# A change to a kernel

A Trainium2 kernel in raw Bass. Each change is traced through the code before it is run; then its result is given, and at the end why.

## The inputs

The reference program's inputs, by name, type and shape:

~~~text
x: float32 [16, 128, 256]
ctx_2048: float32 [16, 128, 256]
mask_BxSx4224_bf0: bool [16, 128, 528]
L0_xattn_wq: float32 [256, 256]
L0_xattn_wk: float32 [256, 256]
L0_xattn_wv: float32 [256, 256]
L0_xattn_wo: float32 [256, 256]
L0_ffn_wa: float32 [256, 16]
L0_ffn_rg: float32 [16, 256, 128]
L0_ffn_rgb: float32 [16, 128]
L0_ffn_rw1: float32 [16, 256, 128]
L0_ffn_rb1: float32 [16, 128]
L0_ffn_rw2: float32 [16, 128, 256]
L0_ffn_rb2: float32 [16, 256]
L0_ffn_sg: float32 [2, 256, 128]
L0_ffn_sgb: float32 [2, 128]
L0_ffn_sw1: float32 [2, 256, 128]
L0_ffn_sb1: float32 [2, 128]
L0_ffn_sw2: float32 [2, 128, 256]
L0_ffn_sb2: float32 [2, 256]
L1_xattn_Wq: float32 [128, 128]
L1_xattn_bq: float32 [128]
L1_xattn_Wk: float32 [32, 128]
L1_xattn_bk: float32 [32]
L1_xattn_Wv: float32 [32, 128]
L1_xattn_bv: float32 [32]
L1_xattn_Wo: float32 [128, 128]
L1_xattn_bo: float32 [128]
L1_ffn_W_up: float32 [1024, 256]
L1_ffn_W_gate: float32 [1024, 256]
L1_ffn_W_down: float32 [256, 1024]
~~~

## The kernel

This version passes the check below. Parts that the changes do not touch are left out, as marked.

~~~python
from contextlib import ExitStack
import numpy as np
import concourse.bass as bass
from concourse import mybir
ALU = mybir.AluOpType
ACT = mybir.ActivationFunctionType
AX = mybir.AxisListType
F32 = mybir.dt.float32
BF16 = mybir.dt.bfloat16
F16 = mybir.dt.float16
U32 = mybir.dt.uint32
I32 = mybir.dt.int32
P = 128
B = 16
D = 256
DB = D // P
GB = 4
NG = B // GB
# ... lines 19 to 21 left out
F = 128
DE = 1024
EB = DE // P
H = 16
KV = 4
HD = P // H
T = D
TERMS = 3
# ... lines 30 to 33 left out
LN_EPS = 1e-5
# ... lines 35 to 40 left out
PAIRS = BLOCKS // 2
SLOTS = BLOCKS * P
SHARED_FIRST = 12
UNITS = [("shared", n // 2, n % 2) for n in range(SHARED_FIRST)]
UNITS += [("routed", n, 0) for n in range(PAIRS)]
UNITS += [("shared", n // 2, n % 2) for n in range(SHARED_FIRST, B)]
LAST_ROUTED = SHARED_FIRST + PAIRS - 1
LOADS = [u for u in UNITS if u[0] == "routed" or u[2] == 0]
XT_SLOTS = 6
WS_SLOTS = 4
YO_SLOTS = 3
# ... lines 52 to 57 stand in the diff
PAIRS_C = GB // 2
SPG = PAIRS_C * KV
STEPS = NG * SPG
def scores_at(s):
# ... lines 62 to 65 left out
def front():
    p = [("rows0", 0), ("xt", 0), ("q", 0), ("rows0", 1), ("k", 0), ("s", 0)]
    mags = {(0, "s"): (0, 1), (0, "kv1"): (2,), (1, "pt"): (3, 4), (1, "s"): (5, 6), (1, "kv1"): (7, 8)}
    high = {(1, "gates"): (0, 1), (2, "pt"): (2,), (2, "k"): (3,), (2, "kv1"): (4, 5), (3, "pt"): (6,), (3, "route"): (7,),
# ... lines 70 to 88 left out
def experts():
    among = {0: [("route", 3), ("gates", 3)], 2: [("rank", 3), ("turned",), ("total",)], 3: [("starts",)], 4: [("blocks",)]}
    for g in range(NG):
        among[7 + g] = [("bias2", g)]
    for i, n in ABS_AT.items():
        among.setdefault(i, []).append(("abs", n))
# ... lines 95 to 102 stand in the diff
        if i + 2 < len(UNITS):
            p += [("hidden", i + 2)]
        p += [("evict", i)]
# ... lines 106 to 112 stand in the diff
        g, o = divmod(s, SPG)
        steps = [(t, k) for t in scores_at(s) for k in range(4)]
        each = len(steps) // 4
        going = s < STEPS
        for n in range(4):
            if n == 1 and s % 2 == 0 and 0 < s <= STEPS:
                p += [("mt", s // 2 - 1)]
# ... lines 120 to 127 left out
            if o == 6 and n % 2 == 0 and going:
                p += [("pv", 2 * (s - 4) + n // 2)] + [("take", s - 4)] * (n // 2)
            if g and going:
                if o == 5 and n == 0:
                    p += [("o1", 2 * g - 1)]
                if o == 6:
                    p += [("xt4", g - 1)] if n == 0 else [("ffn", EB * (g - 1) + n - 1)]
                if o == 7:
# ... lines 136 to 154 stand in the diff
            if o == 5:
                p += [("rows4", g - 1)]
# ... lines 157 to 163 stand in the diff
BANKS = 8
RINGS = {"main": (0, 1, 2, 3, 4, 5, 6), "max": (0, 1, 2), "st": (3, 4, 5, 6), "pv": (7,)}
def tiles_of(piece):
    what, *n = piece
# ... lines 168 to 209 left out
        self.bank, self.full, self.empty, self.parts, self.after, self.counter = {}, {}, {}, {}, {}, {}
        owner, at, filled, emptied = {}, dict.fromkeys(RINGS, 0), {}, {}
# ... lines 212 to 228 left out
def rope_tables():
    inv = (np.float32(1.0) / np.float32(10000.0) ** (np.arange(0, HD, 2, dtype=np.float32) / np.float32(HD)))
# ... lines 231 to 237 left out
def build(nc, a):
    with ExitStack() as ctx:
        def sb(name, shape, dt=F32):
            return ctx.enter_context(nc.sbuf_tensor(name, shape, dt))
        def sem(name):
            return ctx.enter_context(nc.semaphore(name))
        def sems(name, n):
            return [sem(f"{name}{k}") for k in range(n)]
        def part(region, at, size, dt=F32):
# ... lines 247 to 255 left out
        wq1, wq1r = sb("wq1", [P, P]), sb("wq1r", [P, P])
        wk1, wk1r, wv1 = sb("wk1", [P, KV * HD]), sb("wk1r", [P, KV * HD]), sb("wv1", [P, KV * HD])
        bq1, bk1, bv1 = sb("bq1", [P, 2]), sb("bk1", [P, 2]), sb("bv1", [P, KV * HD])
        wo1, bo1 = sb("wo1", [P, P]), sb("bo1", [P, 1])
# ... lines 260 to 266 left out
        minus_half = sb("minus_half", [P, GB])
# ... lines 268 to 271 left out
        stats = [sb(f"stats{n}", [P, B, 6]) for n in range(2)]
        mv = [sb(f"mv{n}", [P, B, 2]) for n in range(2)]
        var = [sb(f"var{n}", [P, B]) for n in range(2)]
        rstd = [sb(f"rstd{n}", [P, B]) for n in range(2)]
# ... lines 276 to 280 left out
        topw = sb("topw", [P, B, 2])
# ... lines 282 to 297 left out
        acc = sb("acc", [P, B, D])
# ... lines 299 to 302 left out
        RW = sb("RW", [P, ES * EW // 2])
# ... lines 304 to 306 left out
        RS = sb("RS", [P, 16384])
# ... lines 308 to 319 left out
        XT = [part(RS, 512 * k, 512, F16).rearrange("p (c n) -> p c n", c=4) for k in range(XT_SLOTS)]
# ... lines 321 to 323 left out
        yo = part(RS, 4608, 512 * YO_SLOTS).rearrange("p (n b k) -> p n b k", n=YO_SLOTS, b=2)
        tpos = part(RS, 6144, 1024, F16)
        ranks_by_choice = part(RS, 7168, 512).rearrange("p (n e) -> p n e", n=2 * B)
        places = part(RS, 7680, 256).rearrange("p (b e) -> p b e", b=B)
# ... lines 328 to 333 stand in the diff
        xhi, xlo = (part(RS, 8192 + 512 * k, 512, F16).rearrange("p (a b) -> p a b", a=DB) for k in range(2))
        xn3 = part(RS, 9216, 1024).rearrange("p (b k) -> p b k", b=GB)
        qr = part(RS, 10240, 1024).rearrange("p (r n k) -> p r n k", r=2, n=2)
        q_rot, qres = (part(RS, 11264 + 1024 * k, 1024).rearrange("p (b k) -> p b k", b=GB) for k in range(2))
        qsplit = part(RS, 13312, 1536, BF16).rearrange("p (b t k) -> p b t k", b=GB, t=TERMS)
        PT = part(RW, 0, 4096).rearrange("p (n i k) -> p n i k", n=4, i=2)
        QS = [part(r, at, 4096, BF16).rearrange("p (b h k) -> p b h k", b=PAIRS_C, h=H) for r, at in ((xrow, 0), (RW, 4096))]
        KS = [part(r, at, 1024, BF16).rearrange("p (b h k) -> p b h k", b=PAIRS_C, h=KV) for r, at in ((tmp, 0), (RS, 15360))]
        WS = [part(RS, 8192 + 768 * k, 768, F16) for k in range(2 * WS_SLOTS)]
        yk = part(RW, 8192, 2048).rearrange("p (b n k) -> p b n k", b=GB, n=2)
        hhi = part(RW, 10240, 2048, F16).rearrange("p (e k) -> p e k", e=EB)
        xn4 = part(RW, 12288, 1024).rearrange("p (b k) -> p b k", b=GB)
        ps = ctx.enter_context(nc.psum_tensor("ps", [P, BANKS, 512], F32))
        xd = nc.dram_tensor("rows_scratch", [B * P, 2 * D], F16, kind="Internal").ap()
# ... lines 348 to 355 stand in the diff
        w_attn0, w_attn0v, w_route, w_attn1 = sem("w_attn0"), sem("w_attn0v"), sem("w_route"), sem("w_attn1")
        w_bias, w_queries = sem("w_bias"), sem("w_queries")
        w_chunk = sems("w_chunk", CHUNKS)
        consts, zeroed, pads = sem("consts"), sem("zeroed"), sem("pads")
        mags_done, mags_full, scale_step = sem("mags_done"), sem("mags_full"), sem("scale_step")
        w_scaled, w_high, w_low = sem("w_scaled"), sem("w_high"), sem("w_low")
        ln_stats, ln_mv, ln_var, ln_rstd, ln_done = (sems(n, 2) for n in ("ln_stats", "ln_mv", "ln_var", "ln_rstd", "ln_done"))
        neg_max, sums_inv = sem("neg_max"), sem("sums_inv")
        row_hi, row_lo, base_sum = sem("row_hi"), sem("row_lo"), sem("base_sum")
        kr_done, k_step, k_split = sem("kr_done"), sem("k_step"), sem("k_split")
        gate_step, counted = sem("gate_step"), sem("counted")
        sort_step, placed, owned = sem("sort_step"), sem("placed"), sem("owned")
        k_stored, xd_stored = sems("k_stored", NG), sems("xd_stored", NG)
        xs_zeroed, scattered = sem("xs_zeroed"), sem("scattered")
        xt_in = sems("xt_in", XT_SLOTS)
        y_hi, y_lo = sem("y_hi"), sem("y_lo")
        w_copied = sem("w_copied")
# ... lines 373 to 385 stand in the diff
        def tile(stage, n, banks=1):
            at = RING.bank[stage, n]
            return ps[:, at, :] if banks == 1 else ps[:, at:at + banks, :].rearrange("p a b -> p (a b)")
        def full(stage, n):
            return filled[RING.counter[stage]], RING.full[stage, n]
        def empty(stage, n, done=None):
            return emptied[stage], RING.empty[stage, n] - (0 if done is None else RING.parts[stage, n] - done)
        def norm(n, g, count=1):
            return (n // 2 * NG + g) * count
# ... lines 395 to 400 stand in the diff
                sp.dma_start(acc[:, GB * g:GB * g + GB, :], a["x"][GB * g:GB * g + GB].rearrange("b s d -> s b d"))\
                    .then_inc(x_in[g], 16)
            def load_ctxT(g):
# ... lines 404 to 419 left out
            for dst, src in ((wq0, "wq0"), (wk0, "wk0")):
                sp.dma_start(dst, a[src].rearrange("(b p) e -> p b e", p=P)).then_inc(w_attn0, 16)
            load_ctxT(0)
            load_x(1)
            for dst, src in ((wv0, "wv0"), (wo0, "wo0")):
                sp.dma_start(dst, a[src].rearrange("(b p) e -> p b e", p=P)).then_inc(w_attn0v, 16)
# ... lines 426 to 430 left out
            for dst, src in ((wk1, "wk1"), (wk1r, "wk1r"), (wv1, "wv1"), (bk1, "bk1"), (rope, "rope")):
                sp.dma_start(dst[:], a[src]).then_inc(w_attn1, 16)
            sp.dma_start(bv1[:], a["bv1"].broadcast_to([P, KV * HD])).then_inc(w_attn1, 16)
# ... lines 434 to 440 left out
            sp.dma_start(iota_e[:], a["iota"].broadcast_to([P, E])).then_inc(w_route, 16)
            for c in range(3):
                load_chunk(c)
            def load_rows(l):
                kind, n, _ = LOADS[l]
# ... lines 446 to 448 left out
                if kind == "shared":
                    sp.wait_ge(xd_stored[n // 2], 16)
                    src = xd
                else:
                    sp.wait_ge(scattered, 16 * 2 * B)
                    src = xs
                sp.dma_start_transpose(XT[slot], src[2 * P * n:2 * P * (n + 1), :]).then_inc(xt_in[slot], 16)
            def at(g):
                if g + 2 < NG:
                    sp.wait_ge(*full("s", 2 * g + 1))
                    load_ctxT(g + 2)
# ... lines 460 to 467 stand in the diff
                                 .broadcast_to([P, BLOCKS, 2 * D])).then_inc(xs_zeroed, 16)
            def kv1(g):
                if g == NG - 1:
# ... lines 471 to 473 left out
                if g + 2 < NG:
# ... lines 475 to 482 left out
            def down(i):
# ... lines 484 to 486 left out
            def evict(i):
                kind, n, _ = UNITS[i]
# ... lines 489 to 492 left out
            def keys(g):
# ... lines 494 to 500 left out
                for i in range(2):
                    for r, term in enumerate((0, 0, 0, 1, 1, 2)):
                        sp.dma_start(KS[g % 2][64 * i + 8 * r:64 * i + 8 * r + 8, :, :, :].rearrange("d b h k -> d b (h k)"),
                                     kd[g, term].rearrange("(b i) d h k -> i d b (h k)", i=2)[i]).then_inc(k_stacked, 16)
            def q1(n):
# ... lines 506 to 513 stand in the diff
                    sp.wait_ge(*full("smax", 64 * (g - 1) + 32 * p))
# ... lines 515 to 524 stand in the diff
                    return
# ... lines 526 to 544 stand in the diff
            sp.wait_ge(stored, 16 * NG)
        @block.gpsimd
        def _(pool):
            pool.memset(ident[:], 0.0).then_inc(zeroed, 1)
# ... lines 549 to 552 left out
            pool.memset(minus_half[:], -0.5).then_inc(consts, 1)
# ... lines 554 to 558 left out
            def rows0(g):
                normalise(0, g)
            def normalise(n, g):
                k, group = n % 2, slice(GB * g, GB * g + GB)
                pool.wait_ge(ln_mv[k], norm(n, g + 1))
                pool.tensor_scalar(var[k][:, group], mv[k][:, group, 1], LN_EPS, None, ALU.add).then_inc(ln_var[k], 1)
                pool.wait_ge(ln_var[k], norm(n, g + 1))
                pool.tensor_tensor(rstd[k][:, group], var[k][:, group], minus_half[:], ALU.pow).then_inc(ln_rstd[k], 1)
# ... lines 567 to 577 left out
            def rows1(g):
                normalise(1, g)
                group = acc[:, GB * g:GB * g + GB, :].rearrange("p b k -> p (b k)")
                pool.wait_ge(ln_done[1], GB * (g + 1))
                pool.tensor_tensor(group, group, xn1[g % 2].rearrange("p b k -> p (b k)"), ALU.add).then_inc(base_sum, 1)
            def kv1(g):
# ... lines 584 to 596 left out
            def scales():
                pool.wait_ge(mags_done, 12)
                pool.partition_all_reduce(mags_all[:], mags6[:], P, bass.bass_isa.ReduceOp.max).then_inc(mags_full, 1)
            def high(n):
# ... lines 601 to 607 left out
            def keys(g):
# ... lines 609 to 612 left out
                pool.wait_ge(k_split, NG)
                pool.memset(KS[1], 1.0).then_inc(pads, 1)
                load_raw(0)
            def load_raw(n):
                if n:
                    pool.wait_ge(tern_done, n)
                else:
                    pool.wait_ge(*full("o", B // 2 - 1))
                pool.dma_start(raw, a[("wup", "wgate", "wdown")[n]]).then_inc(raw_in, 16)
            def blocks():
                pool.wait_ge(placed, 1)
                pool.wait_ge(row_lo, NG)
# ... lines 625 to 628 left out
            def quant(n):
                pool.wait_ge(abs_sums, n + 1)
                pool.partition_all_reduce(wsum[:, n, 1:2], wsum[:, n, 0:1], P, bass.bass_isa.ReduceOp.add).then_inc(abs_total, 1)
                if n < 2:
                    load_raw(n + 1)
            def gather(g):
                if g:
                    pool.wait_ge(combined, 2 * GB * g)
                else:
                    for k in range(YO_SLOTS):
                        pool.wait_ge(y_stored[k], 16 * ((PAIRS - 1 - k) // YO_SLOTS + 1))
# ... lines 640 to 660 stand in the diff
                pool.wait_ge(q_step, 3 * n + 2)
                pool.tensor_copy(qsplit[:, j, 1, :], qres[:, j, :]).then_inc(q_step, 1)
                pool.wait_ge(q_step, 3 * n + 3)
                pool.tensor_tensor(qsplit[:, j, 2, :], qres[:, j, :], qsplit[:, j, 1, :], ALU.subtract).then_inc(q_split, 1)
            def rows4(g):
                normalise(3, g)
            def ffn(n):
                e = n % EB
                pool.wait_ge(h_hi, n + 1)
# ... lines 670 to 677 stand in the diff
                if (what, *n) == ("rows0", 0):
                    masks()
        @block.scalar
        def _(act):
# ... lines 682 to 701 left out
                    act.activation(atT[g % 2][:, 2 * n:2 * n + 2, :, :].rearrange("p a b c -> p (a b c)"), tile("at", 2 * g + n),
                                   ACT.Copy).then_inc(emptied["at"], 1)
            def rows1(g):
                act.wait_ge(ln_done[1], GB * (g + 1))
# ... lines 706 to 716 left out
            def high(n):
# ... lines 718 to 727 left out
            def hidden(i):
                kind, n, e = UNITS[i]
# ... lines 730 to 734 left out
                for b in range(RING.parts["gate", i]):
                    at = slice(0, 2 * P) if kind == "shared" else slice(b * P, (b + 1) * P)
                    if kind == "routed" and n == 0:
                        act.wait_ge(*empty("blocks", 0))
# ... lines 739 to 741 left out
            def split(i):
                act.wait_ge(*empty("up", i))
                if i >= 2:
                    act.wait_ge(*full("down" if UNITS[i - 2][0] == "shared" else "downr", i - 2))
                act.activation(yhi[:, i % 2, :], y_sb[:, i % 2, :], ACT.Copy, scale=fac[:, 4:5]).then_inc(y_hi, 1)
            def evict(i):
                kind, n, _ = UNITS[i]
# ... lines 749 to 754 left out
            def bias2(g):
                act.wait_ge(*full("ct", g))
                if g:
                    act.wait_ge(*full("bias2", 2 * g - 1))
# ... lines 759 to 762 left out
            def st(n):
                act.wait_ge(*full("st", n))
                t, k = divmod(n, 4)
                if t:
                    act.wait_ge(weighted, 2 * (t - 1) + k // 2 + 1)
                act.activation(PT[:, k, :, :].rearrange("p i k -> p (i k)"), tile("st", n, 2), ACT.Exp, scale=float(HD) ** -0.5)\
                    .then_inc(emptied["st"], 1)
            def take(t):
                act.wait_ge(weighted, 2 * t + 2)
# ... lines 772 to 778 stand in the diff
                    .then_inc(emptied["pv"], 1)
            def stack(n):
                g, r = divmod(n, 4)
                for i in range(2):
                    for k, rest in enumerate((mhi, mlo)):
                        act.wait_ge(*empty("mt", n, k + 1))
# ... lines 785 to 791 left out
            def ffn(n):
# ... lines 793 to 803 left out
            def hidden_hi(n):
                e = n % EB
                act.wait_ge(*empty("gate4", n))
                if e == 0 and n:
                    act.wait_ge(*full("down4", 2 * (n // EB) - 1))
                act.activation(hhi[:, e, :], h_sb[:, e % 2, :], ACT.Copy).then_inc(h_hi, 1)
            does = dict(xt=xt, q=q, s=s, at=at, rows1=rows1, xt2=xt2, route=route, high=high, hidden=hidden, split=split,
                        evict=evict, bias2=bias2, abs=magnitudes, st=st, take=take, stack=stack, xt4=xt4, ffn=ffn)
# ... lines 812 to 815 left out
        def _(pe):
# ... lines 817 to 887 left out
                                i = mm(tile("at", 2 * g + n)[:, (j % 2) * D + d * P:(j % 2) * D + (d + 1) * P],
                                       w[:, j, d * P:(d + 1) * P], prT[g % 2][:, j, kb, :], kb == 0, kb == 1)
# ... lines 890 to 899 left out
            def kv1(g):
# ... lines 901 to 951 left out
            def blocks():
# ... lines 953 to 955 left out
                mm(tile("blocks", 0)[0:1, 2 * BLOCKS:3 * BLOCKS], expert_row[:], owner[:])
                for n in range(2):
                    i = mm(tile("blocks", 0)[:, n * BLOCKS:(n + 1) * BLOCKS], biasT[0:E, n * P:(n + 1) * P], owner[:])
                done(i, "blocks")
            def hidden(i):
                kind, n, e = UNITS[i]
# ... lines 962 to 968 left out
                for m, stage in enumerate(("gate", "up")):
                    room(stage, i)
                    for b, w in enumerate(weights(i)):
                        out = tile(stage, i)[:, b * size:(b + 1) * size]
                        for k, (low, rest) in enumerate(((0, 0), (1, 0), (0, 1))):
                            for d in range(DB):
                                at = (2 * m + low) * D + d * F
                                last = mm(out, w[:, at:at + F], XT[slot][:, 2 * rest + d, b * size:(b + 1) * size],
                                          k == 0 and d == 0, k == 2 and d == DB - 1)
                    done(last, stage)
            def weights(i):
                kind, n, e = UNITS[i]
# ... lines 981 to 983 left out
            def down(i):
# ... lines 985 to 987 left out
                for b in range(2):
                    w = weights(i)[b % len(weights(i))]
                    for k, (y, low) in enumerate(((yhi, 0), (yhi, 1), (ylo, 0))):
                        last = mm(tile(stage, i)[:, b * D:(b + 1) * D], y[:, i % 2, b * P:(b + 1) * P],
                                  w[:, (4 + low) * D:(5 + low) * D], k == 0, k == 2)
                done(last, stage)
            def bias2(g):
# ... lines 995 to 1001 left out
                for n in range(2):
                    room("bias2", 2 * g + n)
                    if n == 0:
                        pe.wait_ge(*empty("ct", g))
                    for j in range(2):
                        i = mm(tile("bias2", 2 * g + n)[:, j * D:(j + 1) * D], combT[:, (2 * n + j) * P:(2 * n + j + 1) * P], b2[:])
                    done(i, "bias2")
            def q1(n):
# ... lines 1010 to 1016 stand in the diff
                done(i, "q1")
            def maxima(n):
                t, hh = divmod(n, KV)
                g, r = divmod(t, SPG)
# ... lines 1021 to 1027 stand in the diff
                    room("smax", 2 * n + i)
                for qb in range(2):
                    for i in range(2):
                        rows48 = slice(64 * i, 64 * i + ROWS)
                        last = mm(tile("smax", 2 * n + i)[:, qb * T:(qb + 1) * T],
                                  QS[g % 2][rows48, p, KV * kv + hh, qb * P:(qb + 1) * P], KS[g % 2][rows48, p, kv, :])
                        if qb:
                            done(last, "smax")
            def mt(n):
                room("mt", n)
                pe.wait_ge(*empty("smax", 16 * n + 15))
                done(pe.transpose(tile("mt", n)[0:32, 0:P], M[:, n % 4, :], ident[:]), "mt")
            def st(n):
# ... lines 1041 to 1047 left out
                for i in range(2):
                    rows50 = slice(64 * i, 64 * i + ROWS + 2)
                    last = mm(tile("st", n, 2)[:, i * 512:(i + 1) * 512], KS[g % 2][rows50, p, kv, kb * P:(kb + 1) * P],
                              QS[g % 2][rows50, p, KV * kv + 2 * hf:KV * kv + 2 * hf + 2, :].rearrange("r h k -> r (h k)"))
                done(last, "st")
            def pv(n):
# ... lines 1054 to 1058 left out
                if t == 0 and kb == 0:
                    pe.wait_ge(*empty("v1", NG - 1))
                pe.wait_ge(*empty("st", 4 * t + 2 * kb + 1))
                for i in range(2):
                    at = ((2 * (GB * g + 2 * p + i) + kb) * KV + kv) * (HD + 1)
                    for hh in range(KV):
                        last = mm(tile("pv", t)[32 * hh:32 * hh + 32, i * T:(i + 1) * T], Vs[:, at:at + 32],
# ... lines 1066 to 1068 left out
            def o1(n):
                room("o1", n)
                for i in range(2):
                    pe.wait_ge(normed, 2 * n + i + 1)
                    last = mm(tile("o1", n)[:, i * T:(i + 1) * T], wo1[:], num[:, 2 * (n % 2) + i, :])
# ... lines 1074 to 1076 left out
            def ffn(n):
# ... lines 1078 to 1089 left out
            def down4(g):
# ... lines 1091 to 1098 left out
                                i = mm(tile("down4", 2 * g + n)[:, (j % 2) * D:(j % 2 + 1) * D], h[:, e, j * P:(j + 1) * P],
                                       tern[2][:, e * D:(e + 1) * D], k == 0, k == 2 * EB - 1)
                                k += 1
                    done(i, "down4")
            does = dict(xt=xt, q=q, k=k, s=s, v=v, pt=pt, at=at, o=o, kv1=kv1, xt2=xt2, route=route, rank=rank, turned=turned,
                        total=totals, starts=starts, blocks=blocks, hidden=hidden, down=down, bias2=bias2, q1=q1, max=maxima,
                        mt=mt, st=st, pv=pv, o1=o1, xt4=xt4, ffn=ffn, down4=down4)
# ... lines 1106 to 1109 left out
        def _(dve):
            def statistics(n, t):
                dve.bn_stats(stats[n % 2][:, t, :], acc[:, t, :]).then_inc(ln_stats[n % 2], 1)
            def mean_and_variance(n, g):
                for t in range(GB * g, GB * g + GB):
                    dve.wait_ge(ln_stats[n % 2], norm(n, 0, GB) + t + 1)
                    i = dve.bn_aggr(mv[n % 2][:, t, :], stats[n % 2][:, t, :])
                i.then_inc(ln_mv[n % 2], 1)
            def normalise(n, g, dst):
                dve.wait_ge(ln_rstd[n % 2], norm(n, g + 1))
                dve.wait_ge(ln_mv[n % 2], norm(n, g + 1))
                for j in range(GB):
                    t = GB * g + j
                    dve.tensor_scalar(dst[:, j, :], acc[:, t, :], mv[n % 2][:, t, 0:1], rstd[n % 2][:, t:t + 1], ALU.subtract,
                                      ALU.mult).then_inc(ln_done[n % 2], 1)
# ... lines 1125 to 1129 left out
            def rows0(g):
# ... lines 1131 to 1169 left out
            def rows1(g):
# ... lines 1171 to 1188 left out
            def scales():
# ... lines 1190 to 1212 left out
            def kv1(g):
# ... lines 1214 to 1305 left out
            def blocks():
                dve.wait_ge(*full("blocks", 0))
                dve.tensor_copy(row_of[:], tile("blocks", 0)[0:1, 2 * BLOCKS:3 * BLOCKS]).then_inc(emptied["blocks"], 1)
                dve.tensor_copy(bias_of[:], tile("blocks", 0)[:, 0:2 * BLOCKS]).then_inc(emptied["blocks"], 1)
                for n in range(2):
                    copy_weights(n)
            def hidden(i):
                kind, n, e = UNITS[i]
# ... lines 1314 to 1343 left out
            def evict(i):
                kind, n, _ = UNITS[i]
                if kind == "shared":
# ... lines 1347 to 1350 left out
                    dve.scalar_tensor_tensor(out=at, in0=tile("down", i), scalar=fac[:, 6:7], in1=at, op0=ALU.mult, op1=ALU.add)\
                        .then_inc(emptied["down"], 1)
                    last_sum[n] = empty("down", i)
            last_sum = {}
            def summed(t):
                if t // 2 in last_sum:
                    dve.wait_ge(*last_sum[t // 2])
            def bias2(g):
                for n in (2 * g, 2 * g + 1):
                    dve.wait_ge(*full("bias2", n))
# ... lines 1361 to 1363 left out
                    dve.tensor_tensor(at, at, tile("bias2", n), ALU.add).then_inc(emptied["bias2"], 1)
                    last_sum[n] = empty("bias2", n)
            def quant(n):
# ... lines 1367 to 1376 left out
                dve.scalar_tensor_tensor(out=tern[n][:], in0=raw, scalar=half[:, n, 1:2], in1=tpos, op0=ALU.is_lt,
                                         op1=ALU.subtract).then_inc(tern_done, 1)
                if n == 2:
                    ffn_scales()
            def ffn_scales():
# ... lines 1382 to 1384 left out
                step(1, dve.tensor_scalar(ffn_c[:, 0:1], wscale[:, 0:1], -1.0, None, ALU.mult))
                step(2, dve.reciprocal(ffn_c[:, 2:3], ffn_c[:, 0:1]))
                step(3, dve.tensor_scalar(ffn_c[:, 1:2], ffn_c[:, 2:3], 0.5, None, ALU.mult))
                step(4, dve.tensor_tensor(ffn_c[:, 2:3], wscale[:, 1:2], wscale[:, 2:3], ALU.mult))
                step(5, dve.tensor_tensor(ffn_c[:, 3:4], ffn_c[:, 0:1], ffn_c[:, 2:3], ALU.mult))
# ... lines 1390 to 1412 stand in the diff
                if n >= 2:
                    dve.wait_ge(q_rotated, n - 1)
                for r in range(2):
                    dve.scalar_tensor_tensor(out=qr[:, r, j % 2, :], in0=tile("q1", n)[:, r * T:(r + 1) * T], scalar=bq1[:, r:r + 1],
                                             in1=rope[:, r, :], op0=ALU.add, op1=ALU.mult).then_inc(emptied["q1"], 1)
            def maxima(n):
                t, hh = divmod(n, KV)
# ... lines 1420 to 1426 left out
            def mt(n):
                g, r = divmod(n, 4)
                dve.wait_ge(*full("mt", n))
                if g:
                    dve.wait_ge(m_stacked[r], 64 * g)
                t = tile("mt", n)[0:32, 0:P]
                dve.tensor_scalar(mhi[:, r, :], t, -1.0, None, ALU.mult).then_inc(emptied["mt"], 1)
# ... lines 1434 to 1447 stand in the diff
                dve.wait_ge(*full("o1", n))
                at = acc[:, t:t + 2, :].rearrange("p b k -> p (b k)")
                dve.scalar_tensor_tensor(out=at, in0=tile("o1", n), scalar=bo1[:, 0:1], in1=at, op0=ALU.add, op1=ALU.add)\
                    .then_inc(emptied["o1"], 1)
                dve.wait_ge(*empty("o1", n))
# ... lines 1453 to 1456 left out
            def rows4(g):
                normalise(3, g, xn4)
            def xt4(g):
                for d in range(DB):
                    dve.wait_ge(x_hi, 2 * g + d + 1)
                    dve.tensor_tensor(xlo[:, d, :], tile("xt4", 2 * g + d), xhi[:, d, :], ALU.subtract).then_inc(emptied["xt4"], 1)
            def ffn(n):
# ... lines 1464 to 1469 left out
                dve.scalar_tensor_tensor(out=h_sb[:, e % 2, :], in0=tile("gate4", n), scalar=ffn_c[:, 1:2], in1=s_sb[:, e % 2, :],
                                         op0=ALU.mult, op1=ALU.mult).then_inc(emptied["gate4"], 1)
            def down4(g):
                for n in (2 * g, 2 * g + 1):
                    dve.wait_ge(*full("down4", n))
                    for j in (2 * n, 2 * n + 1):
                        dve.scalar_tensor_tensor(out=acc[:, j, :], in0=tile("down4", n)[:, (j % 2) * D:(j % 2 + 1) * D],
                                                 scalar=ffn_c[:, 3:4], in1=acc[:, j, :], op0=ALU.mult, op1=ALU.add)\
# ... lines 1478 to 1484 stand in the diff
                    does[what](*n)
def layouts(i):
    f = lambda v: np.ascontiguousarray(v)
    heads = np.arange(P).reshape(H, HD)
    by_d = heads.T.reshape(-1)
    turned = np.roll(heads, -(HD // 2), axis=1).T.reshape(-1)
# ... lines 1491 to 1493 left out
    pv = np.arange(P).reshape(KV, KV, HD).transpose(2, 1, 0).reshape(-1)
# ... lines 1495 to 1524 left out
~~~

## The check

Each version is built for the chip and then run in the instruction-level simulator with its race detector on. The run must end, and the outputs must be finite and agree with the reference within bounds. A version can fail by a data race, a semaphore race, a deadlock, NaN or inf, wrong values, a read of memory that it has not written, or a refusal by the build. The simulator fills memory that was never written with NaN and refuses most reads of bytes that still belong to an earlier tile.

## Change 1, to the kernel above

~~~diff
--- before.py
+++ after.py
@@ -52,6 +52,7 @@
 def load_of(i):
     kind, n, _ = UNITS[i]
     return LOADS.index((kind, n, 0))
+SHARED_UNIT = {(n, e): i for i, (kind, n, e) in enumerate(UNITS) if kind == "shared"}
 LAST_USER = {load_of(i): i for i in range(len(UNITS))}
 ABS_AT = {14: 0, 20: 1, 26: 2}
 QUANT_AT = {16: 0, 22: 1, 28: 2}
@@ -95,8 +96,7 @@
     for i, n in QUANT_AT.items():
         among.setdefault(i, []).append(("quant", n))
     among[0].append(("keys", 0))
-    among[LAST_ROUTED + 2] = [("combine", 0)]
-    among[LAST_ROUTED + 3] = [("rows2", 0)]
+    among[LAST_ROUTED + 1] = [("gather", 0)]
     p = [("hidden", 0), ("split", 0), ("hidden", 1), ("split", 1), ("rank", 2), ("xt2", 3)]
     for i in range(len(UNITS)):
         p += [("down", i)]
@@ -106,7 +106,7 @@
         if i + 2 < len(UNITS):
             p += [("split", i + 2)]
         p += among.get(i, [])
-    return p + [("q1", j) for j in range(GB)]
+    return p + [("combine", 0), ("combine", 1), ("rows2", 0), ("q1", 0), ("q1", 1), ("rows2", 1), ("q1", 2), ("q1", 3), ("gather", 1)]
 def attention():
     p = []
     for s in range(STEPS + 3):
@@ -136,19 +136,25 @@
                     p += [("ffn", EB * (g - 1) + 3 + n)]
             if n == 2 and s % 2 == 0 and 0 < s <= STEPS:
                 p += [("stack", s // 2 - 1)]
+        if g and o == 3 and going:
+            p += [("inv", 2 * g - 1)]
         if going and g + 1 < NG:
             if o == 0:
-                p += [("combine", g + 1)]
+                p += [("combine", 2 * (g + 1) + k) for k in range(2)]
             if o == 1:
-                p += [("rows2", g + 1)]
+                p += [("rows2", 2 * (g + 1) + k) for k in range(2)]
             if o == 2:
                 p += [("keys", g + 1)] + [("q1", GB * (g + 1) + j) for j in (0, 1)]
             if o == 3:
                 p += [("q1", GB * (g + 1) + j) for j in (2, 3)]
+            if o == 5 and g + 2 < NG:
+                p += [("gather", g + 2)]
         if g:
+            if o == 1:
+                p += [("inv", 2 * g - 2)]
             if o == 2:
                 p += [("nd", 2 * g - 2)]
-            if o == 3:
+            if o == 3 and going:
                 p += [("o1", 2 * g - 2)]
             if o == 4:
                 p += [("nd", 2 * g - 1)]
@@ -157,7 +163,7 @@
             if o == 7:
                 p += [("ffn", EB * g - 1), ("down4", g - 1)]
     g = NG - 1
-    p += [("pv", 2 * STEPS - 2), ("pv", 2 * STEPS - 1), ("take", STEPS - 1), ("o1", 2 * g), ("nd", 2 * g + 1)]
+    p += [("pv", 2 * STEPS - 2), ("pv", 2 * STEPS - 1), ("take", STEPS - 1), ("o1", 2 * g), ("inv", 2 * g + 1), ("nd", 2 * g + 1)]
     p += [("o1", 2 * g + 1), ("rows4", g), ("xt4", g)] + [("ffn", EB * g + e) for e in range(EB)] + [("down4", g)]
     return p
 PIECES = front() + experts() + attention()
@@ -328,6 +334,7 @@
         biasT = part(RS, 7936, 256)[0:ES, :]
         combT = part(RS, 14848, 512)[0:ES, :]
         s_sb, h_sb = (part(RS, 1024 * k, 1024).rearrange("p (n k) -> p n k", n=2) for k in range(2))
+        inv = sb("inv", [P, PAIRS_C, 64])
         num, den = (part(RS, 2048 + 1024 * k, 1024).rearrange("p (b k) -> p b k", b=GB) for k in range(2))
         U = [part(r, at, 2048).rearrange("p (i h k) -> p i h k", i=2, h=KV) for r, at in ((RS, 4096), (wqkvo, 0))]
         hlo = part(RS, 6144, 2048, F16).rearrange("p (e k) -> p e k", e=EB)
@@ -348,8 +355,7 @@
         xs = nc.dram_tensor("sorted_scratch", [SLOTS, 2 * D], F16, kind="Internal").ap()
         ys = nc.dram_tensor("expert_scratch", [SLOTS, D], F32, kind="Internal").ap()
         kd = nc.dram_tensor("k_scratch", [NG, TERMS, GB, HD, KV, T], BF16, kind="Internal").ap()
-        qd = nc.dram_tensor("q_scratch", [B, TERMS, P, T], BF16, kind="Internal").ap()
-        ud = nc.dram_tensor("pv_scratch", [B // 2, 2, HD + 1, KV, KV, T], F32, kind="Internal").ap()
+        ud = nc.dram_tensor("inv_scratch", [B // 2, KV, 2, KV, T], F32, kind="Internal").ap()
         filled = {name: sem(f"filled_{name}") for name in sorted(set(RING.counter.values()))}
         emptied = {st: sem(f"emptied_{st}") for st in RING.stages}
         x_in, ctx_in, ctxT_in = sems("x_in", NG), sems("ctx_in", 2), sems("ctxT_in", 2)
@@ -373,13 +379,13 @@
         y_stored = sems("y_stored", YO_SLOTS)
         raw_in, abs_sums, abs_total = sem("raw_in"), sem("abs_sums"), sem("abs_total")
         quant_step, tern_done, ffn_consts = sem("quant_step"), sem("tern_done"), sem("ffn_consts")
-        y_back, combined = sem("y_back"), sem("combined")
+        y_back, combined = sems("y_back", PAIRS_C), sem("combined")
         q_rotated, q_step, q_split = sem("q_rotated"), sem("q_step"), sem("q_split")
-        q_stored, q_stacked, k_stacked = sems("q_stored", GB), sems("q_stacked", GB), sem("k_stacked")
+        q_stacked, k_stacked = sems("q_stacked", GB), sem("k_stacked")
         m_stacked = sems("m_stacked", 4)
         weighted = sem("weighted")
-        u_stored, nd_in = sems("u_stored", PAIRS_C), sems("nd_in", PAIRS_C)
-        den_inv, normed = sem("den_inv"), sem("normed")
+        num_in, sums_in, den_in = sems("num_in", PAIRS_C), sems("sums_in", PAIRS_C), sems("den_in", PAIRS_C)
+        den_inv, inv_stored, normed = sem("den_inv"), sem("inv_stored"), sem("normed")
         x_hi, h_hi, h_lo = sem("x_hi"), sem("h_hi"), sem("h_lo")
         stored = sem("stored")
         block = ctx.enter_context(nc.Block())
@@ -395,6 +401,24 @@
         def unit_slots(i):
             n = load_of(i)
             return n % XT_SLOTS, n // XT_SLOTS
+        def add_experts(eng, n):
+            g, p = divmod(n, PAIRS_C)
+            eng.wait_ge(y_back[p], 16 * GB * (g + 1))
+            if n >= 2:
+                eng.wait_ge(*empty("bias2", n))
+                for e in range(2):
+                    eng.wait_ge(*empty("down", SHARED_UNIT[n, e]))
+            for k in range(2):
+                for i in range(2):
+                    t = 2 * n + i
+                    if k:
+                        eng.wait_ge(combined, 4 * n + i + 1)
+                    eng.scalar_tensor_tensor(out=acc[:, t, :], in0=yk[:, t % GB, k, :], scalar=topw[:, t, k:k + 1], in1=acc[:, t, :],
+                                             op0=ALU.mult, op1=ALU.add).then_inc(combined, 1)
+        def normalise_pair(eng, n):
+            for t in (2 * n, 2 * n + 1):
+                eng.tensor_scalar(xn3[:, t % GB, :], acc[:, t, :], mv[0][:, t, 0:1], rstd[0][:, t:t + 1], ALU.subtract, ALU.mult)\
+                    .then_inc(ln_done[0], 1)
         @block.sync
         def _(sp):
             def load_x(g):
@@ -460,8 +484,11 @@
                 if g == 0:
                     for c in range(3, 6):
                         load_chunk(c)
-                    for dst, src in ((wq1, "wq1"), (wq1r, "wq1r"), (bq1, "bq1"), (wo1, "wo1"), (bo1, "bo1")):
+                    for dst, src in ((wq1, "wq1"), (wq1r, "wq1r"), (bq1, "bq1"), (bo1, "bo1")):
                         sp.dma_start(dst[:], a[src]).then_inc(w_queries, 16)
+                    for q in range(KV):
+                        sp.dma_start(wo1[32 * q:32 * q + 32, :], a["wo1"].rearrange("(r q h) e -> q r h e", r=HD, q=KV)[q])\
+                            .then_inc(w_queries, 16)
                 if g == 2:
                     sp.wait_ge(zeroed, 4)
                     sp.dma_start(xs.rearrange("(n p) k -> p n k", p=P), part(zero, 0, 256, F16).rearrange("p (o k) -> p o k", o=1)
@@ -506,8 +533,6 @@
                 g, j = divmod(n, GB)
                 i, p = j % 2, j // 2
                 sp.wait_ge(q_split, n + 1)
-                sp.dma_start(qd[n].rearrange("t p k -> p t k"), qsplit[:, j, :, :]).then_inc(q_stored[j], 16)
-                sp.wait_ge(q_stored[j], 16 * (g + 1))
                 if g >= 2:
                     sp.wait_ge(*full("st", 4 * (SPG * (g - 1) - 1) + 3))
                 if g:
@@ -515,10 +540,9 @@
                 if n == 0:
                     for k in range(NG):
                         sp.wait_ge(xd_stored[k], 16)
-                flat = qd[n].rearrange("t (d h) k -> (t d) (h k)", h=H)
-                for r0, count in ((0, 3), (3, 2), (5, 1)):
-                    at = 64 * i + 8 * r0
-                    sp.dma_start(QS[g % 2][at:at + 8 * count, p, :, :].rearrange("r h k -> r (h k)"), flat[0:8 * count])\
+                for r, term in enumerate((0, 1, 2, 0, 1, 0)):
+                    at = 64 * i + 8 * r
+                    sp.dma_start(QS[g % 2][at:at + 8, p, :, :].rearrange("r h k -> r (h k)"), qsplit[:, j, term, :])\
                         .then_inc(q_stacked[j], 16)
             def take(t):
                 if t % KV != KV - 1:
@@ -526,19 +550,29 @@
                 g, p = divmod(t // KV, PAIRS_C)
                 sp.wait_ge(*empty("pv", t))
                 for q in range(KV):
-                    sp.dma_start(ud[t // KV, :, :, q, :, :].rearrange("i r h k -> r i (h k)"),
-                                 U[p][32 * q:32 * q + HD + 1, :, :, :].rearrange("r i h k -> r i (h k)")).then_inc(u_stored[p], 16)
-                sp.wait_ge(u_stored[p], 16 * KV * (g + 1))
+                    sp.dma_start(inv[32 * q:32 * q + 32, p, :], U[p][32 * q + HD:32 * q + HD + 1, :, :, :].rearrange("r i h k -> r (i h k)"))\
+                        .then_inc(sums_in[p], 16)
                 if g:
                     sp.wait_ge(*full("o1", 2 * (g - 1) + p))
-                for i in range(2):
-                    sp.dma_start(num[:, 2 * p + i, :], ud[t // KV, i, 0:HD].rearrange("r q h k -> (r q h) k")).then_inc(nd_in[p], 16)
-                    sp.dma_start(den[:, 2 * p + i, :], ud[t // KV, i, HD].rearrange("(o q) h k -> o (q h) k", o=1)
-                                 .broadcast_to([HD, H, T])).then_inc(nd_in[p], 16)
+                for q in range(KV):
+                    for i in range(2):
+                        sp.dma_start(num[32 * q:32 * q + 32, 2 * p + i, :], U[p][32 * q:32 * q + HD, i, :, :].rearrange("r h k -> r (h k)"))\
+                            .then_inc(num_in[p], 16)
+            def inverses(n):
+                g, p = divmod(n, PAIRS_C)
+                sp.wait_ge(den_inv, n + 1)
+                sp.dma_start(ud[n].rearrange("q i h (c k) -> (q i h c) k", k=64), inv[:, p, :]).then_inc(inv_stored, 16)
+                sp.wait_ge(inv_stored, 16 * (n + 1))
+                if g:
+                    sp.wait_ge(normed, 2 * (n - 2) + 2)
+                for q in range(KV):
+                    for i in range(2):
+                        sp.dma_start(den[32 * q:32 * q + 32, 2 * p + i, :], ud[n, q, i].rearrange("(o h) k -> o h k", o=1)
+                                     .broadcast_to([HD, KV, T])).then_inc(den_in[p], 16)
             def down4(g):
                 sp.wait_ge(*empty("down4", 2 * g + 1))
                 sp.dma_start(a["out"][GB * g:GB * g + GB].rearrange("b s d -> s b d"), acc[:, GB * g:GB * g + GB, :]).then_inc(stored, 16)
-            does = dict(at=at, kv1=kv1, down=down, evict=evict, keys=keys, q1=q1, take=take, down4=down4)
+            does = dict(at=at, kv1=kv1, down=down, evict=evict, keys=keys, q1=q1, take=take, inv=inverses, down4=down4)
             for what, *n in PIECES:
                 if what in does:
                     does[what](*n)
@@ -640,21 +674,32 @@
                 for n in range(2 * GB):
                     at = 2 * GB * g + n
                     pool.indirect_dma_start(yk[:, n // 2, n % 2, :], None, ys, bass.IndirectOffsetOnAxis(pos[:, at:at + 1], 0))\
-                        .then_inc(y_back, 16)
-            def combine(g):
-                if g == 0:
-                    gather(0)
-                if g + 1 < NG:
-                    gather(g + 1)
-            def rows2(g):
-                normalise(2, g)
+                        .then_inc(y_back[n // GB], 16)
+            def combine(n):
+                if n >= 2:
+                    add_experts(pool, n)
+            def rows2(n):
+                pair = slice(2 * n, 2 * n + 2)
+                pool.wait_ge(ln_mv[0], NG + n + 1)
+                pool.tensor_scalar(var[0][:, pair], mv[0][:, pair, 1], LN_EPS, None, ALU.add).then_inc(ln_var[0], 1)
+                pool.wait_ge(ln_var[0], NG + n + 1)
+                pool.tensor_tensor(rstd[0][:, pair], var[0][:, pair], minus_half[:, 0:2], ALU.pow).then_inc(ln_rstd[0], 1)
+                if n >= 2:
+                    pool.wait_ge(ln_rstd[0], NG + n + 1)
+                    normalise_pair(pool, n)
+            def nd(n):
+                g, p = divmod(n, 2)
+                pool.wait_ge(num_in[p], 16 * 8 * (g + 1))
+                pool.wait_ge(den_in[p], 16 * 8 * (g + 1))
+                for j in (2 * p, 2 * p + 1):
+                    pool.tensor_tensor(num[:, j, :], num[:, j, :], den[:, j, :], ALU.mult).then_inc(normed, 1)
             def q1(n):
                 g, j = divmod(n, GB)
                 pool.wait_ge(*empty("q1", n))
                 pool.tensor_tensor(q_rot[:, j, :], qr[:, 0, j % 2, :], qr[:, 1, j % 2, :], ALU.add).then_inc(q_rotated, 1)
                 pool.wait_ge(q_rotated, n + 1)
                 if g:
-                    pool.wait_ge(q_stored[j], 16 * g)
+                    pool.wait_ge(q_stacked[j], 16 * 6 * g)
                 pool.tensor_copy(qsplit[:, j, 0, :], q_rot[:, j, :]).then_inc(q_step, 1)
                 pool.wait_ge(q_step, 3 * n + 1)
                 pool.tensor_tensor(qres[:, j, :], q_rot[:, j, :], qsplit[:, j, 0, :], ALU.subtract).then_inc(q_step, 1)
@@ -670,8 +715,8 @@
                 if e == 0 and n:
                     pool.wait_ge(*full("down4", 2 * (n // EB) - 1))
                 pool.tensor_tensor(hlo[:, e, :], h_sb[:, e % 2, :], hhi[:, e, :], ALU.subtract).then_inc(h_lo, 1)
-            does = dict(rows0=rows0, rows1=rows1, kv1=kv1, scales=scales, high=high, keys=keys, blocks=blocks, quant=quant, combine=combine,
-                        rows2=rows2, q1=q1, rows4=rows4, ffn=ffn)
+            does = dict(rows0=rows0, rows1=rows1, kv1=kv1, scales=scales, high=high, keys=keys, blocks=blocks, quant=quant, gather=gather,
+                        combine=combine, rows2=rows2, nd=nd, q1=q1, rows4=rows4, ffn=ffn)
             for what, *n in PIECES:
                 if what in does:
                     does[what](*n)
@@ -772,7 +817,8 @@
                 g, p = divmod(t // KV, PAIRS_C)
                 if t % KV == 0:
                     if g:
-                        act.wait_ge(u_stored[p], 16 * KV * g)
+                        act.wait_ge(num_in[p], 16 * 8 * g)
+                        act.wait_ge(sums_in[p], 16 * KV * g)
                     elif p:
                         act.wait_ge(tern_done, 3)
                 act.activation(U[p][:, :, t % KV, :], tile("pv", t).rearrange("p (i k) -> p i k", i=2), ACT.Copy)\
@@ -1010,7 +1056,7 @@
                 g, j = divmod(n, GB)
                 room("q1", n)
                 if n == 0:
-                    pe.wait_ge(w_queries, 16 * 5)
+                    pe.wait_ge(w_queries, 16 * 8)
                 pe.wait_ge(ln_done[0], norm(2, 0, GB) + n + 1)
                 for r, w in enumerate((wq1, wq1r)):
                     i = mm(tile("q1", n)[:, r * T:(r + 1) * T], w[:], xn3[:, j, :])
@@ -1021,7 +1067,7 @@
                 p, kv = divmod(r, KV)
                 if r % KV == 0 and hh == 0:
                     for i in range(2):
-                        pe.wait_ge(q_stacked[2 * p + i], 48 * (g + 1))
+                        pe.wait_ge(q_stacked[2 * p + i], 96 * (g + 1))
                     if p == 0:
                         pe.wait_ge(k_stacked, 16 * 12 * (g + 1))
                 for i in range(2):
@@ -1390,23 +1436,22 @@
                 step(6, dve.tensor_scalar(ffn_c[:, 2:3], ffn_c[:, 3:4], 2.0, None, ALU.mult))
                 dve.wait_ge(tern_done, 3)
                 dve.tensor_copy(ffn_c[:, 3:4], ffn_c[:, 2:3]).then_inc(ffn_consts, 1)
-            def combine(g):
-                dve.wait_ge(y_back, 16 * 2 * GB * (g + 1))
-                for k in range(2):
-                    for j in range(GB):
-                        t = GB * g + j
-                        if k:
-                            dve.wait_ge(combined, 2 * GB * g + j + 1)
-                        else:
-                            summed(t)
-                        dve.scalar_tensor_tensor(out=acc[:, t, :], in0=yk[:, j, k, :], scalar=topw[:, t, k:k + 1], in1=acc[:, t, :],
-                                                 op0=ALU.mult, op1=ALU.add).then_inc(combined, 1)
-                for j in range(GB):
-                    dve.wait_ge(combined, 2 * GB * g + GB + j + 1)
-                    statistics(2, GB * g + j)
-                mean_and_variance(2, g)
-            def rows2(g):
-                normalise(2, g, xn3)
+            def combine(n):
+                if n < 2:
+                    summed(2 * n)
+                    add_experts(dve, n)
+                for i in range(2):
+                    dve.wait_ge(combined, 4 * n + 3 + i)
+                    statistics(2, 2 * n + i)
+                for t in (2 * n, 2 * n + 1):
+                    dve.wait_ge(ln_stats[0], NG * GB + t + 1)
+                    last = dve.bn_aggr(mv[0][:, t, :], stats[0][:, t, :])
+                last.then_inc(ln_mv[0], 1)
+            def rows2(n):
+                if n < 2:
+                    dve.wait_ge(ln_rstd[0], NG + n + 1)
+                    dve.wait_ge(ln_mv[0], NG + n + 1)
+                    normalise_pair(dve, n)
             def q1(n):
                 g, j = divmod(n, GB)
                 dve.wait_ge(*full("q1", n))
@@ -1434,14 +1479,10 @@
                 dve.wait_ge(*empty("mt", n, 1))
                 dve.scalar_tensor_tensor(out=mlo[:, r, :], in0=t, scalar=-1.0, in1=mhi[:, r, :], op0=ALU.mult, op1=ALU.subtract)\
                     .then_inc(emptied["mt"], 1)
-            def nd(n):
-                g, p = divmod(n, 2)
-                dve.wait_ge(nd_in[p], 64 * (g + 1))
-                for i in range(2):
-                    j = 2 * p + i
-                    dve.reciprocal(den[:, j, :], den[:, j, :]).then_inc(den_inv, 1)
-                    dve.wait_ge(den_inv, 2 * n + i + 1)
-                    dve.tensor_tensor(num[:, j, :], num[:, j, :], den[:, j, :], ALU.mult).then_inc(normed, 1)
+            def inverses(n):
+                g, p = divmod(n, PAIRS_C)
+                dve.wait_ge(sums_in[p], 16 * KV * (g + 1))
+                dve.reciprocal(inv[:, p, :], inv[:, p, :]).then_inc(den_inv, 1)
             def o1(n):
                 g, p = divmod(n, 2)
                 t = GB * g + 2 * p
@@ -1478,7 +1519,7 @@
                             .then_inc(emptied["down4"], 1)
             does = dict(rows0=rows0, k=k, s=s, v=v, pt=pt, o=o, rows1=rows1, mags=magnitudes, scales=scales, kv1=kv1, gates=gates,
                         rank=rank, turned=turned, total=totals, starts=starts, blocks=blocks, hidden=hidden, split=split, evict=evict,
-                        bias2=bias2, quant=quant, combine=combine, rows2=rows2, q1=q1, max=maxima, mt=mt, nd=nd, o1=o1, rows4=rows4,
+                        bias2=bias2, quant=quant, combine=combine, rows2=rows2, q1=q1, max=maxima, mt=mt, inv=inverses, o1=o1, rows4=rows4,
                         xt4=xt4, ffn=ffn, down4=down4)
             for what, *n in PIECES:
                 if what in does:
~~~

### Trace

1. Inventory, in diff order.
- `SHARED_UNIT` maps (pair, expert) to a unit index.
- `among[LAST_ROUTED + 1]` gets `gather 0`; combine and rows2 become per pair at the tail; `gather 1` comes last.
- `attention()` gains `inv` and `gather` pieces; the last `inv` is in the tail.
- `inv` is a new SBUF tensor, [128, 2, 64] fp32. `qd` goes; `ud` becomes [8, 4, 2, 4, 256].
- Semaphores: `y_back` is two, `q_stored` goes, and `num_in`, `sums_in`, `den_in`, `inv_stored` are new.
- `add_experts` and `normalise_pair` run on either DVE or Pool.
- `wo1` loads in four blocks, so `w_queries` counts 8 DMAs.
- SP `q1` copies SBUF to SBUF; `take` is rewritten and `inverses` is new.
- Pool gains `combine`, `rows2` pairs and `nd`; ACT and PE thresholds change; DVE `nd` becomes `inverses`.

2. Does the `among` assignment erase a quant piece? `ranks_by_choice` has 512 columns over 32 rows, so E = 16. 4096 assignments in blocks of 128 with 16 experts can need 47 blocks, so BLOCKS should be at least 48 and LAST_ROUTED about 35. Key 36 is clear of `QUANT_AT` key 28 and of the `bias2` keys 7 to 10. The definition of BLOCKS is left out.

3. Gather and `y_back`. n = 0..7 writes `yk[:, n // 2, n % 2]` and increments `y_back[n // 4]`, so each pair gets 4 DMAs, or 64 per group. `add_experts` waits `16 * GB * (g + 1)` = 64, 128, ..., 256, the full count. Reuse of `yk`: `gather(1)` waits `combined` 8, which is 4 for each of pairs 0 and 1. `gather(g + 2)` at o == 5 waits 8(g + 2), reached by the combines at o == 0. It closes.

4. `combined` has two incrementing engines. DVE makes 1..8 for n < 2; Pool makes 9 and up. Can Pool's mix with DVE's? Pool passes `gather(1)`, which waits for 8, before `combine(2)`. In pair 2 the k = 1 waits are 9 and 10, and DVE statistics wait 11 and 12, matching `4 * n + 3 + i`. The last pair waits 31 and 32. The counts match.

5. Who orders Pool's `acc` update after the earlier DVE sums? It waits `empty("bias2", n)` and both `empty("down", SHARED_UNIT[n, e])`. DVE's last sums on tiles 2n and 2n+1 before it come from these. Units cover pairs 0..7 with e 0 and 1, so every key exists. `topw` comes from the gates, far earlier on DVE's FIFO than these increments.

6. Norm counters. `ln_mv[0]` is 4 after norm 0, then one per pair: `NG + n + 1` = 5..12. `ln_stats[0]` is 16 + t + 1. `ln_done[0]` starts at 16 and PE waits `norm(2, 0, GB) + n + 1` = 17..32. DVE makes 17..20 and Pool 21..32. Pool's start needs `ln_mv` 7, which DVE gives after its own `rows2(1)`. Is `xn3[:, 0]` overwritten for t = 4 while PE reads it? Pool `q1(0)` waited `empty("q1", 0)`, which follows the matmul's completion, and precedes `rows2(2)` on Pool. That closes for slots 0..3 alike. Pool also waits `ln_rstd` before reading `rstd`, as the Trainium skill asks when different Q7 cores could be involved.

7. SP `q1`. The source is [128, 256] with partition d·16+h; the destination is 8 rows of 4096 in order (h k). Flat order agrees. Terms (0,1,2,0,1,0) equal the old row sets 3+2+1. Six DMAs give 96 per group, which PE waits. Pool waits `16 * 6 * g` before rewriting `qsplit[:, j]`: n = 4 waits 96, n = 12 waits 288. Both sides keep partitions in dim 0. Unequal shapes with equal counts already occur in the old `den` load ([128, 256] from [8, 16, 256]). Can Pool's new wait deadlock? `q1(12)` at s = 18 needs SP's `q1(8)`, which waits `st(31)`; the `take(7)` schedule puts that no later than s = 11. No cycle.

8. Layout of `num`. U partition is 32q + r, free index i, h, k. For one (q, i), [8, 1024] flows into [32, 256], giving partition 32q + 4r + h. The `wo1` source row is 16r + 4q + h, written to 32q + 4r + h. They agree. The count is 4 + 4 = 8 DMAs, and PE waits `16 * 8`.

9. Inverses. The sum row is 2·4·256 = 2048 values, filling [32, 64] at partition 32q + 16i + 4h + c. The `ud` view `(q i h c) k` is 128 by 64 in the same order. The return broadcasts [4, 256] over 8, giving den partition 32q + 4r + h. All 128 partitions of `inv` are written before the reciprocal: four DMAs, wait 64(g + 1). The reciprocal is before the store (`den_inv`), and the store before the load (`inv_stored`, full 16).

10. Reuse in this chain. U: ACT waits `num_in` 128g and `sums_in` 64g, the totals of 8 and 4 DMAs. `inv[:, p]`: SP waited `inv_stored` before a later `take`. `num`: SP waits `full("o1", 2(g - 1) + p)`. `den`: for n = 2 the wait is `normed` 2, given by `nd(0)`; for n = 7 it is 12, given through `nd(5)`. PE's `normed` thresholds still see two increments per pair.

11. Piece order. `take` runs four or five steps behind; the loop ends at s = 34 and the tail takes 31. `inv(0)` at s = 9 follows `take(3)` at 8; `nd(0)` is at 10 and `o1(0)` at 11. `inv(1)` follows the inner loop of s = 11, where `take(7)` lies. For the end, `inv(6)` is at 33, `nd(6)` at 34; the tail has take 31, o1 6, inv 7, nd 7, o1 7. Each wait points to an earlier piece, so no cycle appears.

12. First use of aliased regions. U[0] overlaps `yo`; `gather(0)` waits every `y_stored`, and combine, norm, q1, scores and pv hang on it. `xn3` over WS hangs on the same chain. `yk` over RW keeps that `y_stored` wait on Pool. `inv` adds 512 bytes per partition; the total cannot be formed.

13. Operand legality. Pool's new `scalar_tensor_tensor` and pointer-scalar `tensor_scalar` touch only SBUF, so the PSUM ban is not met. Whether the builder takes this form on Pool is not printed, and the Trainium skill does not say. DVE reciprocal on SBUF is already used.

14. Weighing. No race, cycle or layout error was found. The riskiest new access is Pool's update of `acc`, closed by the `bias2` and `down` waits and the handover in `gather(1)`. What remains is refusal of Pool's new instruction form. The forecast is a pass.

Verdict before the run: it passes the check (chance of passing: 80 in 100).

### Result

The version was refused by the build.

~~~text
ValueError: I-1036: Engine Pool is invalid for TensorScalarPtr instruction. Must be DVE. A scalar_tensor_tensor runs only on the Vector engine (DVE), and the compiler refuses the program. Use nc.vector.scalar_tensor_tensor
  line 580, in build: @block.gpsimd
  line 722, in _: does[what](*n)
  line 680, in combine: add_experts(pool, n)
  line 416, in add_experts: eng.scalar_tensor_tensor(out=acc[:, t, :], in0=yk[:, t % GB, k, :], scalar=topw[:, t, k:k + 1], in1=acc[:, t, :],
~~~

## Trying a fix

Step 13 named this refusal as the open risk. I-1036 is raised at line 416, the `scalar_tensor_tensor` in `add_experts`, reached from Pool's `combine` at line 680. Pool needs a separate multiply and add for pairs 2 to 7, ordered through a counter that exists already.

~~~diff
--- before.py
+++ after.py
@@ -414,6 +414,12 @@
                     if k:
                         eng.wait_ge(combined, 4 * n + i + 1)
-                    eng.scalar_tensor_tensor(out=acc[:, t, :], in0=yk[:, t % GB, k, :], scalar=topw[:, t, k:k + 1], in1=acc[:, t, :],
-                                             op0=ALU.mult, op1=ALU.add).then_inc(combined, 1)
+                    if n < 2:
+                        eng.scalar_tensor_tensor(out=acc[:, t, :], in0=yk[:, t % GB, k, :], scalar=topw[:, t, k:k + 1], in1=acc[:, t, :],
+                                                 op0=ALU.mult, op1=ALU.add).then_inc(combined, 1)
+                    else:
+                        y = yk[:, t % GB, k, :]
+                        eng.tensor_scalar(y, y, topw[:, t, k:k + 1], None, ALU.mult).then_inc(abs_total, 1)
+                        eng.wait_ge(abs_total, 3 + 4 * (n - 2) + 2 * k + i + 1)
+                        eng.tensor_tensor(acc[:, t, :], acc[:, t, :], y, ALU.add).then_inc(combined, 1)
         def normalise_pair(eng, n):
             for t in (2 * n, 2 * n + 1):
~~~

Pool no longer issues the refused form. `abs_total` stands at 3 after the three `quant` pieces, so the products take it from 4 to 27 and order each one before its add. `combined` keeps its 32 increments, and no semaphore is added. The risks are a refusal of `tensor_scalar` with a pointer scalar on Pool, which `normalise_pair` also uses, a left-out user of `abs_total`, and a second fault in the attention chain. Chance of passing: 77 in 100.

The patched version passed the check.

The run confirms that Pool takes `tensor_scalar` with a pointer scalar and that the counts of `abs_total` and `combined` hold; the patched version was not run on a chip. The patch cures the fault for the check and keeps these sums on Pool. It gives up the fused form: each sum is now two instructions with a wait between, and `yk` is overwritten with the product. The left-out uses of `abs_total` stay unseen.

## Why change 1 failed

The deciding rule is one of engine and instruction form: a `scalar_tensor_tensor` is taken on the Vector engine only. It comes from the build's message. Before the change `combine(g)` issued the sums of every group from DVE, so the form always met its own engine. After it, `add_experts(dve, n)` is still legal for pairs 0 and 1, and the first refused call is the one for n = 2, t = 4, k = 0.

On a chip. The build refuses this version, so no program exists and nothing reaches a chip.

The trace in hindsight. Step 13 went wrong. It reached the deciding instruction, "Pool's new `scalar_tensor_tensor`", tested it only against the PSUM ban, and left its form open: "Whether the builder takes this form on Pool is not printed". Step 14 named refusal as what remained, yet forecast a pass. Legality on Pool was assumed without evidence.

The printed code gave a warning. Before the change every printed `scalar_tensor_tensor` is on `dve`, while Pool's printed elementwise work uses `tensor_scalar`, `tensor_tensor`, `tensor_copy` and `memset`. That pattern does not prove the rule, but it made this the least supported new operation.

Step 13 put the pointer-scalar `tensor_scalar` of `normalise_pair(pool, n)` under the same doubt. The patched version keeps it and adds another of that form, and it passed, so the build accepts that form on Pool.

The recounts of `combined` in step 4 and of `normed` in step 10 hold.

To carry over. When a change passes an engine as an argument or moves an instruction from DVE to Pool, check each instruction form for that engine by itself; `scalar_tensor_tensor` is refused on Pool, while `tensor_scalar` with [P, 1] scalars passes there.
